# A change to a kernel

A Trainium2 kernel in raw Bass. Each change is traced through the code before it is run; then its result is given, and at the end why.

## The inputs

From the reference program:

~~~python
kernel_name = 'mk_dlrm_tower_d1_rec_r8_2e50d0'
~~~

The reference program's inputs, by name, type and shape:

~~~text
dense_ctx: float32 [2048, 16]
ids: int32 [2048, 27]
tbl_0: float32 [1250, 128]
tbl_1: float32 [12500, 128]
tbl_2: float32 [1000, 128]
tbl_3: float32 [1000, 128]
tbl_4: float32 [1250, 128]
tbl_5: float32 [1250, 128]
tbl_6: float32 [1000, 128]
tbl_7: float32 [1000, 128]
tbl_8: float32 [1000, 128]
tbl_9: float32 [125000, 128]
tbl_10: float32 [12500, 128]
tbl_11: float32 [12500, 128]
tbl_12: float32 [1000, 128]
tbl_13: float32 [12500, 128]
tbl_14: float32 [1250, 128]
tbl_15: float32 [12500, 128]
tbl_16: float32 [1000, 128]
tbl_17: float32 [1250, 128]
tbl_18: float32 [1250, 128]
tbl_19: float32 [1000, 128]
tbl_20: float32 [12500, 128]
tbl_21: float32 [1250, 128]
tbl_22: float32 [1000, 128]
tbl_23: float32 [12500, 128]
tbl_24: float32 [1000, 128]
tbl_25: float32 [12500, 128]
tbl_26: float32 [1000, 128]
W_top1: float32 [367, 512]
b_top1: float32 [512]
W_top2: float32 [512, 256]
b_top2: float32 [256]
W_top3: float32 [256, 1]
~~~

## The kernel

This version passes the check below.

~~~python
import concourse.bass as bass
from concourse import mybir
from contextlib import ExitStack
P = 128
BATCH, D = 2048, 128
FEATURES = 27
DENSE = 16
ONEHOT = [2, 3, 6, 7, 8, 12, 16, 19, 22, 24, 26]
GATHERED = [f for f in range(FEATURES) if f not in ONEHOT]
NG, NO = len(GATHERED), len(ONEHOT)
DMA_RING = 4096
BLK = 256
BLOCKS = BATCH // BLK
TILES = BLK // P
NT = BATCH // P
QUAD = 4
NQ = BLK // QUAD
PAD = P // QUAD
VOCAB = 1000
CHUNKS = 8
VP = VOCAB // CHUNKS
PART = 2
PARTS = CHUNKS // PART
MASK_RING = 5
FIRST_RING = MASK_RING + 4
FIRST_PARTS = NO * PARTS
IDB_RING = 3
GROUP = 4
NGR = NG // GROUP
SLOTS = GATHERED + ONEHOT
SLOT = FEATURES
RING = 5
PAIRS = (NO + 1) // 2
def lookup(b, f):
    return NO * b + f
def pair(b, v):
    return PAIRS * b + v
def mask_slot(n):
    return n % FIRST_RING if n < FIRST_PARTS else (n - FIRST_PARTS) % MASK_RING
def mask_before(n):
    return max((m + 1 for m in range(n) if mask_slot(m) == mask_slot(n)), default=0)
def group(t, g):
    return NGR * t + g
UNIT_Q = 8
UNITS = NQ // UNIT_Q
UNITS_TILE = UNITS // TILES
H1, H2 = 512, 256
M1, M2 = H1 // P, H2 // P
MLP_STEPS = M1 + M2 + 1
MLP_FREED = M2 + 1
STRIDE = FEATURES + 1
KMAX = 13
I_CHUNKS = [(0, 9), (9, 18), (18, 26)]
DENSE_HALF = DENSE // 2
DENSE_AT = 9 * KMAX
FAR_AT = 8 * KMAX
BIAS_AT = FAR_AT + 13
K_ROWS = [DENSE_AT + DENSE_HALF, DENSE_AT + DENSE_HALF, BIAS_AT + 1]
PARTS_UNTIL = [6, 12, 18, 24, 29, 34, 39, NO * PARTS]
SPLIT_Z_AT, LAYER1_AT, SPLIT_H1_AT, LAYER2_AT, LAYER3_AT = 3, (3, 4, 5, 6), (5, 7), 7, 0
LATE_LAYER2_AT, LATE_LAYER3_AT = 1, 2
LATE_LAYER1_AT = 5
LOAD_Z_AT = 1
GROUPS_AT = {0: 0, 1: 1, 2: 2, 3: 3}
FIRST_GROUPS_AT = {1: 0, 2: 1, 4: 2, 6: 3}
def unit_parts(u):
    return [(k // PARTS, k % PARTS) for k in range(PARTS_UNTIL[u - 1] if u > 0 else 0, PARTS_UNTIL[u])]
def build(nc, ids_gather, ids_onehot, dense, tables, w1, b1, w2, b2, w3, y):
    f32, f32r, i32 = mybir.dt.float32, mybir.dt.float32r, mybir.dt.int32
    ALU = mybir.AluOpType
    ACT = mybir.ActivationFunctionType
    dots_dram = nc.dram_tensor("dots_dram", (BLOCKS, P, FEATURES * NQ), f32).ap()
    with ExitStack() as ctx:
        def sb(name, shape, dt):
            return ctx.enter_context(nc.sbuf_tensor(name, shape, dt))
        def pb(name, shape):
            return ctx.enter_context(nc.psum_tensor(name, shape, f32))
        def sem(name):
            return ctx.enter_context(nc.semaphore(name))
        tab_hi = sb("tab_hi", [P, NO, CHUNKS, D], f32r)
        tab_lo = sb("tab_lo", [P, NO, CHUNKS, D], f32r)
        emb = sb("emb", [P, 2, BLK * SLOT], f32)
        rows = sb("rows", [P, RING, GROUP, D], f32)
        idx = sb("idx", [P, NG * NT], i32)
        idb = sb("idb", [P, IDB_RING, BLK], i32)
        mask = sb("mask", [P, MASK_RING, PART, BLK], f32r)
        dots = sb("dots", [P, 2, FEATURES * NQ], f32)
        zT = sb("zT", [P, 3, BLK], f32)
        z_hi = sb("z_hi", [P, 3, BLK], f32r)
        z_lo = sb("z_lo", [P, 3, BLK], f32r)
        w1_hi = sb("w1_hi", [P, 3, H1], f32r)
        w1_lo = sb("w1_lo", [P, 3, H1], f32r)
        w2_hi = sb("w2_hi", [P, M1, H2], f32r)
        w2_lo = sb("w2_lo", [P, M1, H2], f32r)
        w3_sb = sb("w3_sb", [P, M2], f32)
        b2_sb = sb("b2_sb", [P, M2], f32)
        h1_hi = sb("h1_hi", [P, M1, BLK], f32r)
        h1_lo = sb("h1_lo", [P, M1, BLK], f32r)
        h2 = sb("h2", [P, M2, BLK], f32)
        ident = sb("ident", [P, P], f32)
        cmp_i = sb("cmp_i", [P, CHUNKS], i32)
        cmp = sb("cmp", [P, CHUNKS], f32)
        STAGES = 6
        staged = [emb[0:VP, 1, k * CHUNKS * D:(k + 1) * CHUNKS * D] for k in range(STAGES)]
        first_idb = [dots[:, f // STAGES, f % STAGES * BLK:(f % STAGES + 1) * BLK].bitcast(i32) for f in range(NO)]
        masks_at = ([mask[:, k] for k in range(MASK_RING)]
                    + [x[:, 2 * k:2 * k + 2, :] for x in (h1_hi, h1_lo) for k in range(M1 // 2)])
        w1_staged = dots[:, 1, 0:3 * H1].rearrange("p (c n) -> p c n", c=3)
        w2_staged = [zT[:, c, :] for c in range(3)] + [h2[:, 0, :]]
        samples = [emb[:, k, :].rearrange("p (b s) -> p b s", s=SLOT) for k in range(2)]
        Y_ROWS, Y_COLS = PAD * (QUAD - 1) + 1, BLK // QUAD
        tile_ps = pb("tile_ps", [P, 2, 512])
        onehot_ps = pb("onehot_ps", [P, 2, 512])
        dots_ps = pb("dots_ps", [P, 2, 512])
        mlp_ps = pb("mlp_ps", [P, 2, 512])
        idx_in = sem("idx_in")
        table_in = [sem(f"table_in{f}") for f in range(NO)]
        first_idb_in = [sem(f"first_idb_in{f}") for f in range(NO)]
        idb_in = [sem(f"idb_in{k}") for k in range(IDB_RING)]
        w1_in = sem("w1_in")
        weights_in = sem("weights_in")
        gathered = [sem(f"gathered{k}") for k in range(RING)]
        ident_zeroed = sem("ident_zeroed")
        ident_ready = sem("ident_ready")
        cmp_iota = sem("cmp_iota")
        cmp_ready = sem("cmp_ready")
        hi_ready = sem("hi_ready")
        lo_ready = sem("lo_ready")
        dots_ps_zero = sem("dots_ps_zero")
        mask_ready = sem("mask_ready")
        mask_used = sem("mask_used")
        tile_ps_full = sem("tile_ps_full")
        tile_ps_empty = sem("tile_ps_empty")
        onehot_ps_empty = sem("onehot_ps_empty")
        dots_ps_full = sem("dots_ps_full")
        dots_ps_empty = sem("dots_ps_empty")
        mlp_ps_full = sem("mlp_ps_full")
        mlp_ps_empty = sem("mlp_ps_empty")
        dots_out = [sem(f"dots_out{k}") for k in range(2)]
        last_out = [sem(f"last_out{q}") for q in range(TILES)]
        z_in = [sem(f"z_in{c}") for c in range(3)]
        late_z_in = [sem(f"late_z_in{c}") for c in range(3)]
        late_dense_in = sem("late_dense_in")
        last_z_in = [sem(f"last_z_in{c}") for c in range(3)]
        dense_in = sem("dense_in")
        z_hi_ready = sem("z_hi_ready")
        z_split = sem("z_split")
        w1_hi_ready = sem("w1_hi_ready")
        w1_lo_ready = sem("w1_lo_ready")
        w2_hi_ready = sem("w2_hi_ready")
        w2_lo_ready = sem("w2_lo_ready")
        ones_ready = sem("ones_ready")
        h1_hi_ready = sem("h1_hi_ready")
        h1_split = sem("h1_split")
        relu2_half_done = sem("relu2_half_done")
        y_out = sem("y_out")
        block = ctx.enter_context(nc.Block())
        LAST = BLOCKS - 1
        LAST_HALF = FEATURES * NQ // TILES
        def dots_store(b, at, src, ng, s):
            dst = bass.AP(dots_dram.tensor, b * P * FEATURES * NQ + at + s * ng,
                          [[FEATURES * QUAD * ng, FEATURES], [QUAD * ng, FEATURES], [1, ng]])
            return dst, src[PAD * s:PAD * s + FEATURES, :].rearrange("p (j g) -> p j g", g=ng)
        def z_loads(b, at, cols, ng):
            row, first = QUAD * ng, b * P * FEATURES * NQ + at
            for c, (a, z) in enumerate(I_CHUNKS):
                yield c, zT[0:(z - a) * KMAX, c, cols], bass.AP(
                    dots_dram.tensor, first + (STRIDE * a + 1) * row,
                    [[row, KMAX], [STRIDE * row, z - a], [1, row]])
            yield 2, zT[FAR_AT:FAR_AT + 13, 2, cols], bass.AP(
                dots_dram.tensor, first + (KMAX + 1) * row, [[STRIDE * row, 13], [1, row]])
        def z_loads_tile(q):
            return z_loads(LAST, q * P * LAST_HALF, slice(q * P, (q + 1) * P), NQ // TILES)
        def dense_load(b):
            return (zT[DENSE_AT:DENSE_AT + DENSE_HALF, 0:2, :],
                    dense[:, b * BLK:(b + 1) * BLK].rearrange("(c p) x -> p c x", c=2))
        last_quarters = [ps[:, i, 0:BLK] for ps in (tile_ps, onehot_ps) for i in range(2)]
        def y_ps(b):
            return dots_ps if b == LAST - 1 else mlp_ps
        def hidden2(b):
            return h2 if b < LAST else zT
        def y_at(b):
            return h2[0:Y_ROWS, 0, 0:Y_COLS] if b < LAST else zT[0:Y_ROWS, 2, 0:Y_COLS]
        @block.sync
        def _(sp):
            def load_idb(b, f):
                n = lookup(b - 1, f)
                if n >= IDB_RING:
                    sp.wait_ge(mask_ready, FIRST_PARTS + PARTS * (n - IDB_RING + 1))
                sp.dma_start(idb[:, n % IDB_RING, :],
                             ids_onehot[f:f + 1, b * BLK:(b + 1) * BLK].broadcast_to([P, BLK])
                             ).then_inc(idb_in[n % IDB_RING], 16)
            def load_first_idb(f):
                sp.dma_start(first_idb[f], ids_onehot[f:f + 1, 0:BLK].broadcast_to([P, BLK])
                             ).then_inc(first_idb_in[f], 16)
            def load_table(f):
                if f >= STAGES:
                    sp.wait_ge(lo_ready, f - STAGES + 1)
                for a, z in ((0, 112), (112, VP)):
                    sp.dma_start(staged[f % STAGES][a:z, :],
                                 tables[ONEHOT[f]].rearrange("(p c) d -> p (c d)", c=CHUNKS)[a:z, :]
                                 ).then_inc(table_in[f], 16)
            def load_weights():
                sp.wait_ge(mask_ready, FIRST_PARTS)
                row = 0
                for c, rows_in in enumerate(K_ROWS[:2] + [BIAS_AT]):
                    sp.dma_start(w1_staged[0:rows_in, c, :], w1[row:row + rows_in, :]).then_inc(w1_in, 16)
                    row += rows_in
                sp.dma_start(w1_staged[BIAS_AT:BIAS_AT + 1, 2, :], b1).then_inc(w1_in, 16)
                for c in range(M1):
                    sp.dma_start(w2_staged[c], w2[c * P:(c + 1) * P, :]).then_inc(weights_in, 16)
                sp.dma_start(w3_sb[:, :], w3).then_inc(weights_in, 16)
                sp.dma_start(b2_sb[:, :], b2).then_inc(weights_in, 16)
            def load_dense(b):
                if b == 0:
                    sp.wait_ge(ones_ready, 1)
                else:
                    sp.wait_ge(z_split, 3 * b)
                sp.dma_start(*dense_load(b)).then_inc(dense_in, 16)
            def store_dots(b, at, src, ng, landed, samples_of_quad=range(QUAD)):
                for s in samples_of_quad:
                    sp.dma_start(*dots_store(b, at, src, ng, s)).then_inc(landed, 16)
            def store_y(b):
                sp.wait_ge(mlp_ps_empty, MLP_FREED * (b + 1) if b < LAST else MLP_FREED * (b + 1) - 1)
                sp.dma_start(y[0:1, b * BLK:(b + 1) * BLK].rearrange("o (q n) -> (o q) n", q=QUAD),
                             h2[0:Y_ROWS:PAD, 0, 0:Y_COLS] if b < LAST else zT[0:Y_ROWS:PAD, 2, 0:Y_COLS]
                             ).then_inc(y_out, 16)
            sp.dma_start(idx[:, :], ids_gather).then_inc(idx_in, 16)
            for f in range(NO):
                load_first_idb(f)
                load_table(f)
            for f in range(IDB_RING):
                load_idb(1, f)
            load_weights()
            for b in range(BLOCKS):
                if b > 0:
                    sp.wait_ge(dots_ps_empty, UNITS * b)
                    store_dots(b - 1, 0, dots[:, (b - 1) % 2, :], NQ, dots_out[(b - 1) % 2], range(QUAD // 2))
                if b < LAST:
                    load_idb(b + 1, IDB_RING)
                if b > 0:
                    store_dots(b - 1, 0, dots[:, (b - 1) % 2, :], NQ, dots_out[(b - 1) % 2],
                               range(QUAD // 2, QUAD))
                    load_dense(b - 1)
                if b < LAST:
                    load_idb(b + 1, IDB_RING + 1)
                if 2 <= b < LAST:
                    store_y(b - 2)
                if b < LAST:
                    for f in range(IDB_RING + 2, NO):
                        load_idb(b + 1, f)
                if b + 2 < BLOCKS:
                    for f in range(IDB_RING):
                        load_idb(b + 2, f)
            sp.wait_ge(dots_out[(LAST - 1) % 2], 16 * QUAD * ((LAST - 1) // 2 + 1))
            for c, dst, src in z_loads(LAST - 1, 0, slice(0, BLK), NQ):
                sp.dma_start(dst, src).then_inc(z_in[c], 16)
            for q in range(TILES):
                sp.wait_ge(dots_ps_empty, UNITS * LAST + UNITS_TILE * (q + 1))
                store_dots(LAST, q * P * LAST_HALF, dots[:, LAST % 2, q * LAST_HALF:(q + 1) * LAST_HALF],
                           NQ // TILES, last_out[q], range(QUAD) if q == 0 else range(QUAD // 2))
                if q == 0:
                    store_y(LAST - 2)
            sp.wait_ge(z_split, 3 * LAST)
            sp.wait_ge(last_out[TILES - 1], 16 * QUAD)
            for c, dst, src in z_loads_tile(TILES - 1):
                if c < 2:
                    sp.dma_start(dst, src).then_inc(last_z_in[c], 16)
            store_y(LAST - 1)
            sp.wait_ge(y_out, 16 * LAST)
            store_y(LAST)
            sp.wait_ge(y_out, 16 * BLOCKS)
        @block.gpsimd
        def _(pool):
            nc.gpsimd.iota(cmp_i[:, :], pattern=[[1, CHUNKS]], base=0, channel_multiplier=CHUNKS
                           ).then_inc(cmp_iota, 1)
            nc.gpsimd.memset(ident[:, :], 0.0).then_inc(ident_zeroed, 1)
            pool.wait_ge(ident_zeroed, 1)
            nc.gpsimd.affine_select(out=ident[:, :], in_=ident[:, :], compare_op=ALU.not_equal, fill=1.0,
                                    base=0, pattern=[[-1, P]], channel_multiplier=1).then_inc(ident_ready, 1)
            pool.wait_ge(ident_ready, 1)
            pool.wait_ge(idx_in, 16)
            for t in range(NT):
                for g in range(NGR):
                    n = group(t, g)
                    if n >= RING:
                        pool.wait_ge(tile_ps_full, n - RING + 1)
                    for i in range(GROUP):
                        feature, at = SLOTS[GROUP * g + i], GROUP * n + i
                        nc.gpsimd.indirect_dma_start(
                            rows[:, n % RING, i, :], None, tables[feature][:, :],
                            bass.IndirectOffsetOnAxis(idx[:, at:at + 1], 0)
                            ).then_inc(gathered[n % RING], 16)
            pool.wait_ge(z_split, 3 * LAST)
            nc.gpsimd.dma_start(*dense_load(LAST)).then_inc(late_dense_in, 16)
            pool.wait_ge(last_out[0], 16 * QUAD)
            for c, dst, src in z_loads_tile(0):
                nc.gpsimd.dma_start(dst, src).then_inc(late_z_in[c], 16)
            pool.wait_ge(last_out[TILES - 1], 16 * QUAD)
            for c, dst, src in z_loads_tile(TILES - 1):
                if c == 2:
                    nc.gpsimd.dma_start(dst, src).then_inc(last_z_in[c], 16)
        @block.scalar
        def _(act):
            def split_hi(f):
                act.wait_ge(table_in[f], 32)
                nc.scalar.copy(tab_hi[0:VP, f, :, :].rearrange("p c d -> p (c d)"), staged[f % STAGES]
                               ).then_inc(hi_ready, 1)
            def empty_onehot(b, v):
                a, z = 2 * v, min(2 * v + 2, NO)
                act.wait_ge(mask_used, PARTS * lookup(b, z))
                nc.scalar.copy(samples[b % 2][:, :, NG + a:NG + z],
                               onehot_ps[:, pair(b, v) % 2, 0:(z - a) * BLK].rearrange(
                                   "p (k b) -> p b k", k=z - a)
                               ).then_inc(onehot_ps_empty, 1)
            def empty_group(t, g):
                b, q, at = t // TILES, t % TILES, GROUP * g
                n = group(t, g)
                act.wait_ge(tile_ps_full, n + 1)
                nc.scalar.copy(samples[b % 2][:, q * P:(q + 1) * P, at:at + GROUP],
                               tile_ps[:, n % 2, :].rearrange("p (k b) -> p b k", k=GROUP)
                               ).then_inc(tile_ps_empty, 1)
            def empty_dots(b, u):
                act.wait_ge(dots_ps_full, UNITS * b + u + 1)
                if u == 0 and b == 1:
                    act.wait_ge(w1_lo_ready, 1)
                if u == 0 and b >= 2:
                    act.wait_ge(dots_out[b % 2], 16 * QUAD * (b // 2))
                if b < LAST:
                    dst = dots[:, b % 2, :].rearrange("p (j g) -> p j g", g=NQ)
                    at = u * UNIT_Q
                else:
                    q = u // UNITS_TILE
                    dst = dots[:, b % 2, :].rearrange("p (q j g) -> p q j g", q=TILES, j=FEATURES)[:, q]
                    at = u % UNITS_TILE * UNIT_Q
                nc.scalar.copy(dst[:, :, at:at + UNIT_Q],
                               dots_ps[:, u % 2, 0:UNIT_Q * FEATURES].rearrange("p (c j) -> p j c", c=UNIT_Q)
                               ).then_inc(dots_ps_empty, 1)
            def load_z(b):
                if b == 0:
                    act.wait_ge(ones_ready, 1)
                else:
                    act.wait_ge(z_split, 3 * b)
                act.wait_ge(dots_out[b % 2], 16 * QUAD * (b // 2 + 1))
                for c, dst, src in z_loads(b, 0, slice(0, BLK), NQ):
                    act.dma_start(dst, src).then_inc(z_in[c], 16)
            def relu1(b, k):
                act.wait_ge(mlp_ps_full, MLP_STEPS * b + 2 * k + 2)
                nc.scalar.activation(h1_hi[:, 2 * k:2 * k + 2, :].rearrange("p m b -> p (m b)"),
                                     mlp_ps[:, k, :], ACT.Relu).then_inc(h1_hi_ready, 1)
            def relu1_quarter(m):
                act.wait_ge(mlp_ps_full, MLP_STEPS * LAST + m)
                nc.scalar.activation(h1_hi[:, m, :], last_quarters[m], ACT.Relu).then_inc(h1_hi_ready, 1)
            def relu2(b):
                if 0 < b < LAST:
                    act.wait_ge(y_out, 16 * b)
                for m in range(M2 if b < LAST else M2 - 1):
                    act.wait_ge(mlp_ps_full, MLP_STEPS * b + M1 + m + 1)
                    nc.scalar.activation(hidden2(b)[:, m, :], mlp_ps[:, m, 0:BLK], ACT.Relu, bias=b2_sb[:, m:m + 1]
                                         ).then_inc(mlp_ps_empty, 1)
            def empty_y(b):
                act.wait_ge(mlp_ps_full, MLP_STEPS * (b + 1) + (M1 if b == LAST - 1 else 0))
                nc.scalar.copy(y_at(b), y_ps(b)[0:Y_ROWS, 0, 0:Y_COLS]).then_inc(mlp_ps_empty, 1)
            def split_w1_hi():
                act.wait_ge(w1_in, 16 * 4)
                for c in range(3):
                    moved = nc.scalar.copy(w1_hi[0:K_ROWS[c], c, :], w1_staged[0:K_ROWS[c], c, :])
                moved.then_inc(w1_hi_ready, 1)
            def split_w2_hi():
                act.wait_ge(weights_in, 16 * (M1 + 2))
                for c in range(M1):
                    moved = nc.scalar.copy(w2_hi[:, c, :], w2_staged[c])
                moved.then_inc(w2_hi_ready, 1)
            split_hi(0)
            split_hi(1)
            for f in range(NO):
                if f + 2 < NO:
                    split_hi(f + 2)
                if f % 2 == 1 or f == NO - 1:
                    empty_onehot(0, f // 2)
                if f in FIRST_GROUPS_AT:
                    empty_group(0, FIRST_GROUPS_AT[f])
            for b in range(BLOCKS):
                for u in range(UNITS):
                    t = TILES * b + u // UNITS_TILE + 1
                    g = GROUPS_AT[u % UNITS_TILE]
                    if t < NT:
                        if t == TILES and g == 0:
                            act.wait_ge(lo_ready, NO)
                        empty_group(t, g)
                    empty_dots(b, u)
                    if b < LAST:
                        for f, h in unit_parts(u):
                            if h == PARTS - 1 and (f % 2 == 1 or f == NO - 1):
                                if b == 0 and f == 1:
                                    act.wait_ge(lo_ready, NO)
                                empty_onehot(b + 1, f // 2)
                    if b == 0 and u == 4:
                        split_w1_hi()
                    if b == 0 and u == 5:
                        split_w2_hi()
                    if 0 < b < LAST and u == LOAD_Z_AT:
                        load_z(b - 1)
                    if 1 < b < LAST and u == LAYER3_AT:
                        empty_y(b - 2)
                    if b == LAST and u == LATE_LAYER2_AT:
                        relu2(b - 2)
                    if b == LAST and u == LATE_LAYER3_AT:
                        empty_y(b - 2)
                    if 0 < b < LAST:
                        for k in range(M1 // 2):
                            if u == LAYER1_AT[2 * k + 1]:
                                relu1(b - 1, k)
                        if u == LAYER2_AT and b < LAST - 1:
                            relu2(b - 1)
            act.wait_ge(dots_ps_empty, UNITS * BLOCKS)
            for s in range(QUAD // 2, QUAD):
                act.dma_start(*dots_store(LAST, (TILES - 1) * P * LAST_HALF, dots[:, LAST % 2, (TILES - 1) * LAST_HALF:],
                                          NQ // TILES, s)).then_inc(last_out[TILES - 1], 16)
            for k in range(M1 // 2):
                relu1(LAST - 1, k)
            relu2(LAST - 1)
            for m in range(M1):
                relu1_quarter(m)
            empty_y(LAST - 1)
            relu2(LAST)
            empty_y(LAST)
        @block.vector
        def _(dve):
            def masks(b, f, h):
                k = lookup(b - 1, f)
                if h == 0 and b == 0:
                    dve.wait_ge(first_idb_in[f], 16)
                if h == 0 and b > 0:
                    dve.wait_ge(idb_in[k % IDB_RING], 16 * (k // IDB_RING + 1))
                ids = first_idb[f] if b == 0 else idb[:, k % IDB_RING, :]
                n = PARTS * lookup(b, f) + h
                if mask_before(n) > 0:
                    dve.wait_ge(mask_used, mask_before(n))
                for c in range(PART):
                    at = h * PART + c
                    made = nc.vector.tensor_scalar(masks_at[mask_slot(n)][0:VP, c, :], ids[0:VP, :],
                                                   cmp[0:VP, at:at + 1], None, ALU.is_equal)
                made.then_inc(mask_ready, 1)
            def split_lo(f):
                dve.wait_ge(hi_ready, f + 1)
                nc.vector.tensor_tensor(
                    tab_lo[0:VP, f, :, :].rearrange("p c d -> p (c d)"), staged[f % STAGES],
                    tab_hi[0:VP, f, :, :].rearrange("p c d -> p (c d)").bitcast(f32),
                    ALU.subtract).then_inc(lo_ready, 1)
            def split_w1_lo():
                dve.wait_ge(w1_hi_ready, 1)
                for c in range(3):
                    made = nc.vector.tensor_tensor(w1_lo[0:K_ROWS[c], c, :], w1_staged[0:K_ROWS[c], c, :],
                                                   w1_hi[0:K_ROWS[c], c, :].bitcast(f32), ALU.subtract)
                made.then_inc(w1_lo_ready, 1)
            def split_w2_lo():
                dve.wait_ge(w2_hi_ready, 1)
                for c in range(M1):
                    made = nc.vector.tensor_tensor(w2_lo[:, c, :], w2_staged[c],
                                                   w2_hi[:, c, :].bitcast(f32), ALU.subtract)
                made.then_inc(w2_lo_ready, 1)
                dve.wait_ge(w2_lo_ready, 1)
                nc.vector.memset(zT[BIAS_AT // 32 * 32:P, 2, :], 1.0).then_inc(ones_ready, 1)
            def split_z(b, c):
                if c == 0:
                    dve.wait_ge(dense_in, 16 * (b + 1))
                dve.wait_ge(z_in[c], (32 if c == 2 else 16) * (b + 1))
                nc.vector.tensor_copy(z_hi[0:K_ROWS[c], c, :], zT[0:K_ROWS[c], c, :]
                                      ).then_inc(z_hi_ready, 1)
                dve.wait_ge(z_hi_ready, 3 * b + c + 1)
                nc.vector.tensor_tensor(z_lo[0:K_ROWS[c], c, :], zT[0:K_ROWS[c], c, :],
                                        z_hi[0:K_ROWS[c], c, :].bitcast(f32), ALU.subtract
                                        ).then_inc(z_split, 1)
            def split_z_tile(q, c):
                if q == 0:
                    if c == 0:
                        dve.wait_ge(late_dense_in, 16)
                    dve.wait_ge(late_z_in[c], 32 if c == 2 else 16)
                else:
                    dve.wait_ge(last_z_in[c], 32 if c == 2 else 16)
                k, cols = K_ROWS[c], slice(q * P, (q + 1) * P)
                nc.vector.tensor_copy(z_hi[0:k, c, cols], zT[0:k, c, cols]).then_inc(z_hi_ready, 1)
                dve.wait_ge(z_hi_ready, 3 * (LAST + q) + c + 1)
                nc.vector.tensor_tensor(z_lo[0:k, c, cols], zT[0:k, c, cols], z_hi[0:k, c, cols].bitcast(f32),
                                        ALU.subtract).then_inc(z_split, 1)
            def split_h1(b, k):
                dve.wait_ge(h1_hi_ready, M1 // 2 * b + k + 1)
                lo, hi = [x[:, 2 * k:2 * k + 2, :].rearrange("p m b -> p (m b)") for x in (h1_lo, h1_hi)]
                nc.vector.scalar_tensor_tensor(lo, mlp_ps[:, k, :], 0.0, hi.bitcast(f32), ALU.max,
                                               ALU.subtract).then_inc(h1_split, 1)
            def split_h1_quarter(m):
                dve.wait_ge(h1_hi_ready, M1 // 2 * LAST + m + 1)
                nc.vector.scalar_tensor_tensor(h1_lo[:, m, :], last_quarters[m], 0.0, h1_hi[:, m, :].bitcast(f32),
                                               ALU.max, ALU.subtract).then_inc(h1_split, 1)
            def relu2_half():
                dve.wait_ge(mlp_ps_full, MLP_STEPS * LAST + M1 + M2)
                nc.vector.tensor_scalar(hidden2(LAST)[:, 1, :], mlp_ps[:, 1, 0:BLK], b2_sb[:, 1:2], 0.0, ALU.add,
                                        ALU.max).then_inc(relu2_half_done, 1)
            dve.wait_ge(cmp_iota, 1)
            nc.vector.tensor_copy(cmp[:, :], cmp_i[:, :]).then_inc(cmp_ready, 1)
            nc.vector.memset(dots_ps[:, :, :], 0.0).then_inc(dots_ps_zero, 1)
            dve.wait_ge(cmp_ready, 1)
            for f in range(NO):
                for h in range(PARTS):
                    masks(0, f, h)
                    if f > 0 and h == PARTS // 2 - 1:
                        split_lo(f - 1)
            split_lo(NO - 1)
            for b in range(BLOCKS):
                for u in range(UNITS):
                    if b < LAST:
                        for i, (f, h) in enumerate(unit_parts(u)):
                            masks(b + 1, f, h)
                            if b > 0 and u == SPLIT_Z_AT and i % 2 == 1:
                                split_z(b - 1, i // 2)
                            if b > 0 and i == 1 and u in SPLIT_H1_AT:
                                split_h1(b - 1, SPLIT_H1_AT.index(u))
                    if b == 0 and u == 4:
                        split_w1_lo()
                    if b == 0 and u == 5:
                        split_w2_lo()
            for c in range(3):
                split_z(LAST - 1, c)
            for k in range(M1 // 2):
                split_h1(LAST - 1, k)
            for q in range(TILES):
                for c in range(3):
                    split_z_tile(q, c)
            for m in range(M1):
                split_h1_quarter(m)
            relu2_half()
        @block.tensor
        def _(pe):
            def onehot(b, f, h):
                n = pair(b, f // 2)
                if f % 2 == 0 and h == 0 and n >= 2:
                    pe.wait_ge(onehot_ps_empty, n - 1)
                if b == 0 and h == 0:
                    pe.wait_ge(lo_ready, f + 1)
                out = onehot_ps[:, n % 2, f % 2 * BLK:(f % 2 + 1) * BLK]
                k = PARTS * lookup(b, f) + h
                pe.wait_ge(mask_ready, k + 1)
                for c in range(PART):
                    at = h * PART + c
                    ones = masks_at[mask_slot(k)][0:VP, c, :]
                    nc.tensor.matmul(out, tab_hi[0:VP, f, at, :], ones, start=(at == 0), stop=False)
                    done = nc.tensor.matmul(out, tab_lo[0:VP, f, at, :], ones,
                                            start=False, stop=(at == CHUNKS - 1))
                done.then_inc(mask_used, 1)
            def tile_group(t, g):
                n = group(t, g)
                if n >= 2:
                    pe.wait_ge(tile_ps_empty, n - 1)
                pe.wait_ge(gathered[n % RING], 16 * GROUP * (n // RING + 1))
                for i in range(GROUP):
                    done = nc.tensor.transpose(tile_ps[:, n % 2, i * P:(i + 1) * P], rows[:, n % RING, i, :],
                                               ident[:, :])
                done.then_inc(tile_ps_full, 1)
            def dot_unit(b, u):
                n = UNITS * b + u
                if n >= 2:
                    pe.wait_ge(dots_ps_empty, n - 1)
                if u % UNITS_TILE == 0:
                    pe.wait_ge(tile_ps_empty, group(TILES * b + u // UNITS_TILE + 1, 0))
                    pe.wait_ge(onehot_ps_empty, pair(b + 1, 0))
                for i in range(UNIT_Q):
                    for s in range(QUAD):
                        sample = samples[b % 2][:, (u * UNIT_Q + i) * QUAD + s, 0:FEATURES]
                        done = nc.tensor.matmul(
                            dots_ps[PAD * s:PAD * s + FEATURES, u % 2, i * FEATURES:(i + 1) * FEATURES],
                            sample, sample, start=True, stop=True)
                done.then_inc(dots_ps_full, 1)
            def product(out, w_hi, w_lo, x_hi, x_lo, first, last):
                nc.tensor.matmul(out, w_hi, x_hi, start=first, stop=False)
                nc.tensor.matmul(out, w_lo, x_hi, start=False, stop=False)
                return nc.tensor.matmul(out, w_hi, x_lo, start=False, stop=last)
            def layer1(b, m):
                if m == 0 and b > 0:
                    pe.wait_ge(mlp_ps_empty, MLP_FREED * b)
                if m == 0 and b == 0:
                    pe.wait_ge(w1_lo_ready, 1)
                for c in range(3):
                    if m == 0:
                        pe.wait_ge(z_split, 3 * b + c + 1)
                    k, cols = K_ROWS[c], slice(m * P, (m + 1) * P)
                    done = product(mlp_ps[:, m // 2, m % 2 * BLK:(m % 2 + 1) * BLK],
                                   w1_hi[0:k, c, cols], w1_lo[0:k, c, cols],
                                   z_hi[0:k, c, :], z_lo[0:k, c, :], c == 0, c == 2)
                done.then_inc(mlp_ps_full, 1)
            def layer2(b):
                if b == 0:
                    pe.wait_ge(w2_lo_ready, 1)
                for m in range(M2):
                    for c in range(M1):
                        if m == 0 and c % 2 == 0:
                            pe.wait_ge(h1_split, M1 // 2 * b + c // 2 + 1)
                        cols = slice(m * P, (m + 1) * P)
                        done = product(mlp_ps[:, m, 0:BLK], w2_hi[:, c, cols], w2_lo[:, c, cols],
                                       h1_hi[:, c, :], h1_lo[:, c, :], c == 0, c == M1 - 1)
                    done.then_inc(mlp_ps_full, 1)
            def layer3(b):
                if b == 0:
                    pe.wait_ge(weights_in, 16 * (M1 + 2))
                pe.wait_ge(mlp_ps_empty, MLP_FREED * b + (M2 if b < LAST else M2 - 1))
                if b == LAST:
                    pe.wait_ge(relu2_half_done, 1)
                if b == LAST - 1:
                    pe.wait_ge(dots_ps_empty, UNITS * BLOCKS)
                for c in range(M2):
                    for q in range(QUAD):
                        if b < LAST:
                            at = q * NQ // QUAD
                            x = hidden2(b)[:, c, 0:BLK].rearrange("p (s g) -> p g s", s=QUAD)[:, at:at + NQ // QUAD, :]
                        else:
                            at = q % 2 * NQ // QUAD
                            x = hidden2(b)[:, c, q // 2 * P:(q // 2 + 1) * P].rearrange(
                                "p (s g) -> p g s", s=QUAD)[:, at:at + NQ // QUAD, :]
                        done = nc.tensor.matmul(y_ps(b)[PAD * q:PAD * q + 1, 0, 0:Y_COLS], w3_sb[:, c:c + 1], x,
                                                start=(c == 0), stop=(c == M2 - 1))
                done.then_inc(mlp_ps_full, 1)
            def last_layer1():
                pe.wait_ge(tile_ps_empty, group(NT, 0))
                for c in range(3):
                    pe.wait_ge(z_split, 3 * (LAST + TILES - 1) + c + 1)
                    for m in range(M1):
                        k, cols = K_ROWS[c], slice(m * P, (m + 1) * P)
                        done = product(last_quarters[m], w1_hi[0:k, c, cols], w1_lo[0:k, c, cols],
                                       z_hi[0:k, c, :], z_lo[0:k, c, :], c == 0, c == 2)
                        if c == 2:
                            done.then_inc(mlp_ps_full, 1)
            def last_layer2():
                pe.wait_ge(mlp_ps_empty, MLP_FREED * (LAST - 1) + M2)
                for c in range(M1):
                    pe.wait_ge(h1_split, M1 // 2 * LAST + c + 1)
                    for m in range(M2):
                        cols = slice(m * P, (m + 1) * P)
                        done = product(mlp_ps[:, m, 0:BLK], w2_hi[:, c, cols], w2_lo[:, c, cols],
                                       h1_hi[:, c, :], h1_lo[:, c, :], c == 0, c == M1 - 1)
                        if c == M1 - 1:
                            done.then_inc(mlp_ps_full, 1)
            pe.wait_ge(ident_ready, 1)
            for f in range(NO):
                for h in range(PARTS):
                    onehot(0, f, h)
                if f in FIRST_GROUPS_AT:
                    tile_group(0, FIRST_GROUPS_AT[f])
            pe.wait_ge(dots_ps_zero, 1)
            for b in range(BLOCKS):
                for u in range(UNITS):
                    t = TILES * b + u // UNITS_TILE + 1
                    if t < NT:
                        tile_group(t, GROUPS_AT[u % UNITS_TILE])
                    dot_unit(b, u)
                    if b < LAST:
                        for f, h in unit_parts(u):
                            onehot(b + 1, f, h)
                    if 1 < b < LAST and u == LAYER3_AT:
                        layer3(b - 2)
                    if b == LAST and u == LATE_LAYER2_AT:
                        layer2(b - 2)
                    if b == LAST and u == LATE_LAYER3_AT:
                        layer3(b - 2)
                    if b == LAST and u == LATE_LAYER1_AT:
                        for m in range(M1 // 2):
                            layer1(b - 1, m)
                    if 0 < b < LAST:
                        if u in LAYER1_AT:
                            layer1(b - 1, LAYER1_AT.index(u))
                        if u == LAYER2_AT and b < LAST - 1:
                            layer2(b - 1)
            for m in range(M1 // 2, M1):
                layer1(LAST - 1, m)
            layer2(LAST - 1)
            last_layer1()
            layer3(LAST - 1)
            last_layer2()
            layer3(LAST)
def pair_column(a, c):
    i, j = min(a, c), max(a, c)
    return j * (j - 1) // 2 + i
def layer1_rows():
    pairs = FEATURES * (FEATURES - 1) // 2
    def pair(row):
        return pair_column(SLOTS[row // FEATURES], SLOTS[row % FEATURES])
    order = []
    for c, (a, z) in enumerate(I_CHUNKS):
        order += [pair(STRIDE * i + k) for k in range(1, KMAX + 1) for i in range(a, z)]
        if c < 2:
            order += [pairs + c * DENSE_HALF + i for i in range(DENSE_HALF)]
    order += [pair(STRIDE * i + KMAX + 1) for i in range(13)]
    return order
def kernel(**inputs):
    import numpy as _np
    import concourse.bacc as _bacc
    from concourse import mybir as _mybir
    from concourse.bass_utils import run_bass_kernel_spmd as _run
    nc = _bacc.Bacc("TRN2", target_bir_lowering=False, num_devices=1,
                    dynamic_dma_scratch_size=DMA_RING)
    ids = _np.asarray(inputs["ids"])
    dense = _np.asarray(inputs["dense_ctx"])
    split = (BLOCKS - 1) * BLK
    arrays = {
        "ids_gather": _np.stack([ids[t * P:(t + 1) * P, f] for t in range(NT) for f in GATHERED], axis=1),
        "ids_onehot": ids[:, ONEHOT].T,
        "dense": _np.concatenate([
            dense[:split].reshape(BLOCKS - 1, NQ, QUAD, DENSE).transpose(3, 0, 2, 1).reshape(DENSE, -1),
            dense[split:].reshape(TILES, NQ // TILES, QUAD, DENSE).transpose(3, 0, 2, 1).reshape(DENSE, -1),
        ], axis=1),
        "w1": _np.asarray(inputs["W_top1"])[layer1_rows(), :],
        "b1": _np.asarray(inputs["b_top1"]).reshape(1, H1),
        "w2": _np.asarray(inputs["W_top2"]),
        "b2": _np.asarray(inputs["b_top2"]).reshape(M2, P).T,
        "w3": _np.asarray(inputs["W_top3"]).reshape(M2, P).T,
    }
    for f in range(FEATURES):
        arrays[f"tbl_{f}"] = _np.asarray(inputs[f"tbl_{f}"])
    arrays = {k: _np.ascontiguousarray(v) for k, v in arrays.items()}
    aps = {k: nc.dram_tensor(k, v.shape, _mybir.dt.from_np(v.dtype), kind="ExternalInput").ap()
           for k, v in arrays.items()}
    y = nc.dram_tensor("y", (1, BATCH), _mybir.dt.float32, kind="ExternalOutput").ap()
    build(nc, aps["ids_gather"], aps["ids_onehot"], aps["dense"], [aps[f"tbl_{f}"] for f in range(FEATURES)],
          aps["w1"], aps["b1"], aps["w2"], aps["b2"], aps["w3"], y)
    r = _run(nc, [arrays], core_ids=[0])
    return r.results[0]["y"].reshape(BATCH, 1)
~~~

## The check

Each version is built for the chip and then run in the instruction-level simulator with its race detector on. The run must end, and the outputs must be finite and agree with the reference within bounds. A version can fail by a data race, a semaphore race, a deadlock, NaN or inf, wrong values, a read of memory that it has not written, or a refusal by the build. The simulator fills memory that was never written with NaN and refuses most reads of bytes that still belong to an earlier tile.

## Change 1, to the kernel above

~~~diff
--- before.py
+++ after.py
@@ -24,6 +24,9 @@
 MASK_RING = 5
 FIRST_RING = MASK_RING + 4
 FIRST_PARTS = NO * PARTS
+ACT_FEATURES = [3, 5, 7, 9]
+ACT_PART = PARTS - 1
+IDS_RING = 4
 IDB_RING = 3
 GROUP = 4
 NGR = NG // GROUP
@@ -39,6 +42,12 @@
     return n % FIRST_RING if n < FIRST_PARTS else (n - FIRST_PARTS) % MASK_RING
 def mask_before(n):
     return max((m + 1 for m in range(n) if mask_slot(m) == mask_slot(n)), default=0)
+def by_act(b, f, h):
+    return b == 0 and h == ACT_PART and f in ACT_FEATURES
+def act_masks(f):
+    return sum(g <= f for g in ACT_FEATURES)
+def dve_masks(n):
+    return n - sum(PARTS * f + ACT_PART < n for f in ACT_FEATURES)
 def group(t, g):
     return NGR * t + g
 UNIT_Q = 8
@@ -102,7 +111,9 @@
         cmp = sb("cmp", [P, CHUNKS], f32)
         STAGES = 6
         staged = [emb[0:VP, 1, k * CHUNKS * D:(k + 1) * CHUNKS * D] for k in range(STAGES)]
-        first_idb = [dots[:, f // STAGES, f % STAGES * BLK:(f % STAGES + 1) * BLK].bitcast(i32) for f in range(NO)]
+        first_ids = h2[0:NO, 1, :].bitcast(i32)
+        first_idf, ident_r = z_hi[:, 0, :], z_lo[:, 0, 0:P]
+        first_idb = [dots[:, f // STAGES, f % STAGES * BLK:(f % STAGES + 1) * BLK] for f in range(NO)]
         masks_at = ([mask[:, k] for k in range(MASK_RING)]
                     + [x[:, 2 * k:2 * k + 2, :] for x in (h1_hi, h1_lo) for k in range(M1 // 2)])
         w1_staged = dots[:, 1, 0:3 * H1].rearrange("p (c n) -> p c n", c=3)
@@ -115,7 +126,14 @@
         mlp_ps = pb("mlp_ps", [P, 2, 512])
         idx_in = sem("idx_in")
         table_in = [sem(f"table_in{f}") for f in range(NO)]
-        first_idb_in = [sem(f"first_idb_in{f}") for f in range(NO)]
+        first_ids_in = sem("first_ids_in")
+        first_idf_zeroed = sem("first_idf_zeroed")
+        first_idf_ready = sem("first_idf_ready")
+        ident_r_ready = sem("ident_r_ready")
+        ids_ps_full = sem("ids_ps_full")
+        first_idb_ready = sem("first_idb_ready")
+        act_distance = sem("act_distance")
+        act_mask_ready = sem("act_mask_ready")
         idb_in = [sem(f"idb_in{k}") for k in range(IDB_RING)]
         w1_in = sem("w1_in")
         weights_in = sem("weights_in")
@@ -186,13 +204,10 @@
             def load_idb(b, f):
                 n = lookup(b - 1, f)
                 if n >= IDB_RING:
-                    sp.wait_ge(mask_ready, FIRST_PARTS + PARTS * (n - IDB_RING + 1))
+                    sp.wait_ge(mask_ready, dve_masks(FIRST_PARTS + PARTS * (n - IDB_RING + 1)))
                 sp.dma_start(idb[:, n % IDB_RING, :],
                              ids_onehot[f:f + 1, b * BLK:(b + 1) * BLK].broadcast_to([P, BLK])
                              ).then_inc(idb_in[n % IDB_RING], 16)
-            def load_first_idb(f):
-                sp.dma_start(first_idb[f], ids_onehot[f:f + 1, 0:BLK].broadcast_to([P, BLK])
-                             ).then_inc(first_idb_in[f], 16)
             def load_table(f):
                 if f >= STAGES:
                     sp.wait_ge(lo_ready, f - STAGES + 1)
@@ -201,7 +216,8 @@
                                  tables[ONEHOT[f]].rearrange("(p c) d -> p (c d)", c=CHUNKS)[a:z, :]
                                  ).then_inc(table_in[f], 16)
             def load_weights():
-                sp.wait_ge(mask_ready, FIRST_PARTS)
+                sp.wait_ge(mask_ready, dve_masks(FIRST_PARTS))
+                sp.wait_ge(act_mask_ready, len(ACT_FEATURES))
                 row = 0
                 for c, rows_in in enumerate(K_ROWS[:2] + [BIAS_AT]):
                     sp.dma_start(w1_staged[0:rows_in, c, :], w1[row:row + rows_in, :]).then_inc(w1_in, 16)
@@ -225,9 +241,9 @@
                 sp.dma_start(y[0:1, b * BLK:(b + 1) * BLK].rearrange("o (q n) -> (o q) n", q=QUAD),
                              h2[0:Y_ROWS:PAD, 0, 0:Y_COLS] if b < LAST else zT[0:Y_ROWS:PAD, 2, 0:Y_COLS]
                              ).then_inc(y_out, 16)
+            sp.dma_start(first_ids, ids_onehot[:, 0:BLK]).then_inc(first_ids_in, 16)
             sp.dma_start(idx[:, :], ids_gather).then_inc(idx_in, 16)
             for f in range(NO):
-                load_first_idb(f)
                 load_table(f)
             for f in range(IDB_RING):
                 load_idb(1, f)
@@ -306,6 +322,21 @@
                 act.wait_ge(table_in[f], 32)
                 nc.scalar.copy(tab_hi[0:VP, f, :, :].rearrange("p c d -> p (c d)"), staged[f % STAGES]
                                ).then_inc(hi_ready, 1)
+            def act_mask(f):
+                n = PARTS * f + ACT_PART
+                slot = masks_at[mask_slot(n)][0:VP]
+                act.wait_ge(cmp_ready, 1)
+                act.wait_ge(first_idb_ready, f // 2 + 1)
+                if mask_before(n) > 0:
+                    act.wait_ge(mask_used, mask_before(n))
+                for c in range(PART):
+                    at = ACT_PART * PART + c
+                    far = nc.scalar.activation(slot[:, c, :], first_idb[f][0:VP, :], ACT.Abs,
+                                               bias=cmp[0:VP, at:at + 1], scale=-1.0)
+                far.then_inc(act_distance, 1)
+                act.wait_ge(act_distance, act_masks(f))
+                nc.scalar.activation(slot, slot.bitcast(f32), ACT.Relu, bias=1.0, scale=-1.0
+                                     ).then_inc(act_mask_ready, 1)
             def empty_onehot(b, v):
                 a, z = 2 * v, min(2 * v + 2, NO)
                 act.wait_ge(mask_used, PARTS * lookup(b, z))
@@ -371,15 +402,25 @@
                 for c in range(M1):
                     moved = nc.scalar.copy(w2_hi[:, c, :], w2_staged[c])
                 moved.then_inc(w2_hi_ready, 1)
-            split_hi(0)
-            split_hi(1)
+            def empty_ids(v):
+                a, z = 2 * v, min(2 * v + 2, NO)
+                act.wait_ge(ids_ps_full, z)
+                at = a % STAGES * BLK
+                nc.scalar.copy(dots[:, a // STAGES, at:at + (z - a) * BLK], mlp_ps[:, v % 2, 0:(z - a) * BLK]
+                               ).then_inc(first_idb_ready, 1)
+            empty_ids(0)
+            empty_ids(1)
             for f in range(NO):
-                if f + 2 < NO:
-                    split_hi(f + 2)
-                if f % 2 == 1 or f == NO - 1:
-                    empty_onehot(0, f // 2)
-                if f in FIRST_GROUPS_AT:
-                    empty_group(0, FIRST_GROUPS_AT[f])
+                split_hi(f)
+                if f + 2 < PAIRS:
+                    empty_ids(f + 2)
+                if f in ACT_FEATURES:
+                    act_mask(f)
+                if f > 0 and f % 2 == 0:
+                    empty_onehot(0, f // 2 - 1)
+                if f - 1 in FIRST_GROUPS_AT:
+                    empty_group(0, FIRST_GROUPS_AT[f - 1])
+            empty_onehot(0, PAIRS - 1)
             for b in range(BLOCKS):
                 for u in range(UNITS):
                     t = TILES * b + u // UNITS_TILE + 1
@@ -430,7 +471,7 @@
             def masks(b, f, h):
                 k = lookup(b - 1, f)
                 if h == 0 and b == 0:
-                    dve.wait_ge(first_idb_in[f], 16)
+                    dve.wait_ge(first_idb_ready, f // 2 + 1)
                 if h == 0 and b > 0:
                     dve.wait_ge(idb_in[k % IDB_RING], 16 * (k // IDB_RING + 1))
                 ids = first_idb[f] if b == 0 else idb[:, k % IDB_RING, :]
@@ -497,13 +538,20 @@
                 dve.wait_ge(mlp_ps_full, MLP_STEPS * LAST + M1 + M2)
                 nc.vector.tensor_scalar(hidden2(LAST)[:, 1, :], mlp_ps[:, 1, 0:BLK], b2_sb[:, 1:2], 0.0, ALU.add,
                                         ALU.max).then_inc(relu2_half_done, 1)
+            nc.vector.memset(first_idf.bitcast(f32), 0.0).then_inc(first_idf_zeroed, 1)
             dve.wait_ge(cmp_iota, 1)
             nc.vector.tensor_copy(cmp[:, :], cmp_i[:, :]).then_inc(cmp_ready, 1)
+            dve.wait_ge(first_idf_zeroed, 1)
+            dve.wait_ge(first_ids_in, 16)
+            nc.vector.tensor_copy(first_idf[0:NO, :], first_ids).then_inc(first_idf_ready, 1)
+            dve.wait_ge(ident_ready, 1)
+            nc.vector.tensor_copy(ident_r, ident[:, :]).then_inc(ident_r_ready, 1)
             nc.vector.memset(dots_ps[:, :, :], 0.0).then_inc(dots_ps_zero, 1)
             dve.wait_ge(cmp_ready, 1)
             for f in range(NO):
                 for h in range(PARTS):
-                    masks(0, f, h)
+                    if not by_act(0, f, h):
+                        masks(0, f, h)
                     if f > 0 and h == PARTS // 2 - 1:
                         split_lo(f - 1)
             split_lo(NO - 1)
@@ -540,7 +588,10 @@
                     pe.wait_ge(lo_ready, f + 1)
                 out = onehot_ps[:, n % 2, f % 2 * BLK:(f % 2 + 1) * BLK]
                 k = PARTS * lookup(b, f) + h
-                pe.wait_ge(mask_ready, k + 1)
+                if by_act(b, f, h):
+                    pe.wait_ge(act_mask_ready, act_masks(f))
+                else:
+                    pe.wait_ge(mask_ready, dve_masks(k + 1))
                 for c in range(PART):
                     at = h * PART + c
                     ones = masks_at[mask_slot(k)][0:VP, c, :]
@@ -639,10 +690,22 @@
                                        h1_hi[:, c, :], h1_lo[:, c, :], c == 0, c == M1 - 1)
                         if c == M1 - 1:
                             done.then_inc(mlp_ps_full, 1)
-            pe.wait_ge(ident_ready, 1)
+            def broadcast_ids(f):
+                if f >= IDS_RING:
+                    pe.wait_ge(first_idb_ready, f // 2 - 1)
+                nc.tensor.matmul(mlp_ps[:, f // 2 % 2, f % 2 * BLK:(f % 2 + 1) * BLK],
+                                 ident_r[:, f:f + 1].broadcast_to([P, P]), first_idf,
+                                 start=True, stop=True).then_inc(ids_ps_full, 1)
+            pe.wait_ge(ident_r_ready, 1)
+            pe.wait_ge(first_idf_ready, 1)
+            for f in range(2 * IDS_RING):
+                broadcast_ids(f)
             for f in range(NO):
                 for h in range(PARTS):
                     onehot(0, f, h)
+                if f == 0:
+                    for g in range(2 * IDS_RING, NO):
+                        broadcast_ids(g)
                 if f in FIRST_GROUPS_AT:
                     tile_group(0, FIRST_GROUPS_AT[f])
             pe.wait_ge(dots_ps_zero, 1)
~~~

### Trace

1. Hunks, in order.
- Constants: `ACT_FEATURES = [3, 5, 7, 9]`, `ACT_PART = 3`, `IDS_RING = 4`, with `by_act`, `act_masks` and `dve_masks`.
- Aliases: `first_ids` is `h2[0:11, 1, :]` as i32, `first_idf` is `z_hi[:, 0, :]`, `ident_r` is `z_lo[:, 0, 0:128]`. `first_idb` stays in `dots` but is now f32.
- Semaphores: `first_idb_in[f]` goes; eight are added.
- SP: `load_first_idb` goes and one ids load comes. The `load_idb` and `load_weights` thresholds use `dve_masks`, plus an `act_mask_ready` wait.
- ACT: `act_mask`, `empty_ids`, and a reordered prologue.
- DVE: memset and copies into `z_hi`/`z_lo`; four masks skipped; new wait in `masks`.
- PE: `broadcast_ids` into `mlp_ps`; split mask waits; the `ident_ready` wait is replaced.

2. Ids data path. Does the matmul compute the broadcast? The stationary operand is `ident_r[:, f:f+1].broadcast_to([P, P])`, so every column is the unit vector e_f. `lhsT.T @ rhs` then gives row f of `first_idf` on all 128 partitions, 256 columns (1 KiB) in half a bank. Rows 11..127 of the moving operand are read too; they come from the memset, so there is no 0 times NaN. Ids below 1000 are small integers, and the ALU on DVE is fp32, exact below 2^24. Reduced f32r precision still holds ten bits if the split scheme works at all.

3. Writes before those reads. The memset increments `first_idf_zeroed`, DVE waits for it and for `first_ids_in` 16, and then the copy over rows 0..10 increments `first_idf_ready`. The identity copy follows `ident_ready`. PE waits for `ident_r_ready` and `first_idf_ready`. Pool reaches `ident_ready` before its `idx_in` wait, so nothing circular arises. PE lost its direct `ident_ready` wait, but `tile_group` reads `ident` after `ident_r_ready`, which DVE raises only after `ident_ready`.

4. `mlp_ps` ring. f=0,1 fill bank 0; f=2,3 bank 1. f=4,5 wait `first_idb_ready` 1, meaning `empty_ids(0)` has left bank 0; f=6,7 wait 2. f=8,9 wait 3 (`empty_ids(2)`, bank 0), f=10 waits 4 (`empty_ids(3)`, bank 1). ACT reads pair v only at `ids_ps_full` z = 2, 4, 6, 8, 10, 11. Engine accesses of one bank therefore never meet. The second `start=True` in a bank clears bits and not data, and each product is one matmul, so nothing is lost. Could `layer1(0, 0)` later overwrite a bank being read? It waits `w1_lo_ready`, which follows `w1_hi_ready`, raised by ACT long after `empty_ids(5)`.

5. `first_idb` contents. `empty_ids(v)` writes `dots[:, a // 6, a % 6 * 256 ...]`: v=2 covers 1024..1535 of half 0, v=3 begins half 1 at 0, v=5 writes 256 columns at 1024. Pairs never straddle. DVE waits `f // 2 + 1`, matching one increment per pair. The later DMA of w1 over half 1 waits `mask_ready` 40 and `act_mask_ready` 4, covering both readers. `empty_dots(0, 0)` over half 0 needs `dots_ps_full`, after PE consumed all 44 parts.

6. Mask counts. `dve_masks(44)` = 40. For k=14, PE waits 15; k=15 waits `act_mask_ready` 1; k=16 waits `dve_masks(17)` = 16, which is exactly parts 0..14 and 16. For k=43 it waits 40. `load_idb` with n=3 waits `dve_masks(48)` = 44, i.e. 40 plus four parts of the next block's feature 0. Last trips differ by the same four.

7. ACT mask values and slots. Abs with scale -1 and bias `cmp` gives |cmp - id|; Relu with scale -1 and bias 1 gives 1 on equality and 0 for any integer distance of at least 1. Rounding of a large distance cannot bring it under 1. Parts n=15, 23, 31, 39 use slots 6, 5, 4, 3, and wait `mask_used` 7, 15, 23, 31. Is the in-place second pass safe? `far.then_inc(act_distance, 1)` and the wait for 1, 2, 3, 4 order it; ACT is strict FIFO, so the c=0 Abs precedes the c=1 Abs. The next DVE users, n=24 for slot 6 and n=47 for slot 3, wait 16 and 40, which PE raises after consuming ACT's part.

8. Does the start-up loop lock? ACT drains ids 0 and 1, then `split_hi(0)`, `empty_ids(2)` (full 6: PE needs ready 1), `split_hi(1)`, `empty_ids(3)` (full 8: ready 2). PE then enters `onehot(0, 0, 0)`, waiting `lo_ready` 1; DVE makes parts 0..5 with `first_idb_ready` 1 and runs `split_lo(0)`. `empty_ids(4)` needs full 10, which PE gives after feature 0 with ready 3. Part 9 on DVE needs `mask_used` 1, available.

9. Middle trips. ACT f=3: `split_hi(3)` comes after `empty_onehot(0, 0)` (used 8) and group 0 (PE after f=1). PE f=3 needs `lo_ready` 4, DVE part 17 needs used 9, PE f=2 h=0: available. `act_mask(3)` needs used 7. It precedes `empty_group(0, 1)`, whose transposes follow PE f=2. PE f=4 needs `onehot_ps_empty` 1, raised at ACT f=2; its `tile_group(0, 2)` needs `tile_ps_empty` 1. PE f=6 needs empty 2, raised at ACT f=4, and group 3 needs `tile_ps_empty` 2, raised at ACT f=3. `split_hi(7)` follows `empty_onehot(0, 2)` (used 24, PE end of f=5), with part 23 from `act_mask(5)` earlier. No cycle.

10. Last trips. ACT f=9: `split_hi(9)` after used 32, then part 39 with used 31. DVE part 41 needs used 33, in PE f=8. PE f=10 needs `onehot_ps_empty` 4 (ACT f=8) and `lo_ready` 11; `split_lo(10)` follows part 43, needing used 35. Then ACT waits 40 and 44. All six pairs are emptied once.

11. Aliased storage afterwards. `z_hi`, `z_lo` chunk 0 are rewritten by `split_z(0, 0)` at b=1; DVE has by then waited for `first_idb_ready` 6, which follows the last broadcast's `ids_ps_full` 11. `h2[:, 1]` is rewritten by `relu2`, far behind `first_idf_ready`. `w2_staged` uses only `h2[:, 0]`.

12. Legality. Start partitions are 0 everywhere; the PSUM output is fp32; the broadcast is a step-0 free dimension, with dim 0 still one row per partition. One open point is that the zeros are written through `first_idf.bitcast(f32)` while PE reads them as f32r; the Trainium skill does not say whether a producer's dtype matters. The relu's `bias=1.0` is a constant the engine takes as an immediate or pointer. Nothing printed forbids either.

13. Weighing. No fault was followed to a failure. The riskiest access is the reuse of `mlp_ps` banks by `broadcast_ids`, closed by `pe.wait_ge(first_idb_ready, f // 2 - 1)`. What remains is a possible builder objection to the f32-written zeros or the step-0 f32r weights. The forecast is a pass.

Verdict before the run: it passes the check (chance of passing: 82 in 100).

### Result

The version passed the check.

## Why change 1 passed

A near version failed with a data race:

~~~text
PsumBankConflict: PSUM bank conflict (core 0): DVE READ(mlp_ps) and the earlier PE WRITE(mlp_ps) both use PSUM bank 6, partitions 0-31, and nothing orders them: the earlier instruction is PE instruction #2 and engine DVE is only synchronized with PE instructions through #1.
Prior Instruction I-3059 :  PE Matmult out=[dt.float32@mlp_ps_set+256:[[1024, 128], [1, 256]]] in=[dt.float32@dots_set:[[3456, 128], [1, 256]], dt.float32@ident_set+1:[[128, 128], [0, 128]]] start_tensor_calc=True stop_tensor_calc=True tile_size=(128, 128) tile_position=(0, 0)  update:S[first_idb_ready]++1
[cut]
~~~

From that version to this one (the hunks that bear on the fault; 4 others are left out):

~~~diff
--- before.py
+++ after.py
@@ -113,5 +113,6 @@
         staged = [emb[0:VP, 1, k * CHUNKS * D:(k + 1) * CHUNKS * D] for k in range(STAGES)]
         first_ids = h2[0:NO, 1, :].bitcast(i32)
-        first_idf = dots[:, 0, 0:BLK]
+        first_idf, ident_r = z_hi[:, 0, :], z_lo[:, 0, 0:P]
+        first_idb = [dots[:, f // STAGES, f % STAGES * BLK:(f % STAGES + 1) * BLK] for f in range(NO)]
         masks_at = ([mask[:, k] for k in range(MASK_RING)]
                     + [x[:, 2 * k:2 * k + 2, :] for x in (h1_hi, h1_lo) for k in range(M1 // 2)])
@@ -129,4 +130,6 @@
         first_idf_zeroed = sem("first_idf_zeroed")
         first_idf_ready = sem("first_idf_ready")
+        ident_r_ready = sem("ident_r_ready")
+        ids_ps_full = sem("ids_ps_full")
         first_idb_ready = sem("first_idb_ready")
         act_distance = sem("act_distance")
@@ -190,5 +193,4 @@
             return (zT[DENSE_AT:DENSE_AT + DENSE_HALF, 0:2, :],
                     dense[:, b * BLK:(b + 1) * BLK].rearrange("(c p) x -> p c x", c=2))
-        first_idb = [mlp_ps[:, k // 2, k % 2 * BLK:(k % 2 + 1) * BLK] for k in range(IDS_RING)]
         last_quarters = [ps[:, i, 0:BLK] for ps in (tile_ps, onehot_ps) for i in range(2)]
         def y_ps(b):
@@ -323,10 +327,10 @@
                 slot = masks_at[mask_slot(n)][0:VP]
                 act.wait_ge(cmp_ready, 1)
-                act.wait_ge(first_idb_ready, f + 1)
+                act.wait_ge(first_idb_ready, f // 2 + 1)
                 if mask_before(n) > 0:
                     act.wait_ge(mask_used, mask_before(n))
                 for c in range(PART):
                     at = ACT_PART * PART + c
-                    far = nc.scalar.activation(slot[:, c, :], first_idb[f % IDS_RING][0:VP, :], ACT.Abs,
+                    far = nc.scalar.activation(slot[:, c, :], first_idb[f][0:VP, :], ACT.Abs,
                                                bias=cmp[0:VP, at:at + 1], scale=-1.0)
                 far.then_inc(act_distance, 1)
@@ -399,6 +403,16 @@
                     moved = nc.scalar.copy(w2_hi[:, c, :], w2_staged[c])
                 moved.then_inc(w2_hi_ready, 1)
+            def empty_ids(v):
+                a, z = 2 * v, min(2 * v + 2, NO)
+                act.wait_ge(ids_ps_full, z)
+                at = a % STAGES * BLK
+                nc.scalar.copy(dots[:, a // STAGES, at:at + (z - a) * BLK], mlp_ps[:, v % 2, 0:(z - a) * BLK]
+                               ).then_inc(first_idb_ready, 1)
+            empty_ids(0)
+            empty_ids(1)
             for f in range(NO):
                 split_hi(f)
+                if f + 2 < PAIRS:
+                    empty_ids(f + 2)
                 if f in ACT_FEATURES:
                     act_mask(f)
@@ -458,8 +472,8 @@
                 k = lookup(b - 1, f)
                 if h == 0 and b == 0:
-                    dve.wait_ge(first_idb_ready, f + 1)
+                    dve.wait_ge(first_idb_ready, f // 2 + 1)
                 if h == 0 and b > 0:
                     dve.wait_ge(idb_in[k % IDB_RING], 16 * (k // IDB_RING + 1))
-                ids = first_idb[f % IDS_RING] if b == 0 else idb[:, k % IDB_RING, :]
+                ids = first_idb[f] if b == 0 else idb[:, k % IDB_RING, :]
                 n = PARTS * lookup(b, f) + h
                 if mask_before(n) > 0:
@@ -676,15 +692,19 @@
                             done.then_inc(mlp_ps_full, 1)
             def broadcast_ids(f):
-                nc.tensor.matmul(first_idb[f % IDS_RING], ident[:, f:f + 1].broadcast_to([P, P]), first_idf,
-                                 start=True, stop=True).then_inc(first_idb_ready, 1)
-            pe.wait_ge(ident_ready, 1)
+                if f >= IDS_RING:
+                    pe.wait_ge(first_idb_ready, f // 2 - 1)
+                nc.tensor.matmul(mlp_ps[:, f // 2 % 2, f % 2 * BLK:(f % 2 + 1) * BLK],
+                                 ident_r[:, f:f + 1].broadcast_to([P, P]), first_idf,
+                                 start=True, stop=True).then_inc(ids_ps_full, 1)
+            pe.wait_ge(ident_r_ready, 1)
             pe.wait_ge(first_idf_ready, 1)
-            for f in range(IDS_RING):
+            for f in range(2 * IDS_RING):
                 broadcast_ids(f)
             for f in range(NO):
                 for h in range(PARTS):
                     onehot(0, f, h)
-                if f + IDS_RING < NO:
-                    broadcast_ids(f + IDS_RING)
+                if f == 0:
+                    for g in range(2 * IDS_RING, NO):
+                        broadcast_ids(g)
                 if f in FIRST_GROUPS_AT:
                     tile_group(0, FIRST_GROUPS_AT[f])
~~~

The easiest place to break is the start-up reuse of `mlp_ps`: two broadcasts share a bank, and another engine must read them. PE writes f=0 and f=1 into the two halves of one bank. ACT is its only reader there, and `act.wait_ge(ids_ps_full, z)` with z = 2 holds `empty_ids(0)` until both writes are done. PE returns to that bank at f=4 only after `pe.wait_ge(first_idb_ready, f // 2 - 1)`, here 1.

In the near version `first_idb` was `mlp_ps` itself, and `masks` waited `first_idb_ready` at `f + 1`. With value 1, DVE could read f=0 while the f=1 matmul was still writing the other half. The message shows this: the write is at `mlp_ps_set+256`, in PSUM bank 6, and DVE is synchronized with PE only through #1, while that write is #2. The near version's `broadcast_ids` also had no wait in front of a later write to the bank.

Now the DVE masks and ACT's distance pass read the copy in `dots`, gated by `f // 2 + 1`. The deciding rule is on the PSUM skill page and in the message: two engines may not use one bank and quadrant at once, even at disjoint columns.

The trace in hindsight. The forecast was right. Step 4 decided it: it followed both banks through `ids_ps_full` 2, 4, 6, 8, 10, 11 and the PE waits 1, 2, 3, 4, and those numbers recount correctly. The counts in steps 6 to 10 also hold. Step 7 rested on an inference: "ACT is strict FIFO, so the c=0 Abs precedes the c=1 Abs" takes queue order for completion order, which the skill page's FIFO statement does not itself give. Step 2's "holds ten bits" was a guess about f32r, and the pass supports it for these ids in the simulator. The doubts in step 12 (zeros written through `bitcast(f32)`, the step-0 stationary operand, `bias=1.0`) are settled for the build and the simulator. A chip run is not run.

To carry over. When a change puts several matmul outputs into one PSUM bank for another engine to read, check that the reader waits for the last write into that bank, not only for its own columns, and that the next write there waits for the reader.
